# Attention phase: value projection moved to another PSUM bank, with the per-head schedule on TensorE, ScalarE and VectorE rearranged around it

A Trainium2 kernel in raw Bass, reviewed for correctness before it was run.

## The reference

~~~python
import numpy as np
import jax
import jax.numpy as jnp
def _softmax(x, axis=-1):
    return jax.nn.softmax(x, axis=axis)
def _gelu(x):
    return jax.nn.gelu(x, approximate=True)
def _silu(x):
    return jax.nn.silu(x)
def _sigmoid(x):
    return jax.nn.sigmoid(x)
def _layernorm(x, axis=-1, eps=1e-05):
    m = jnp.mean(x, axis=axis, keepdims=True)
    v = jnp.var(x, axis=axis, keepdims=True)
    return (x - m) / jnp.sqrt(v + eps)
def _scatter_add(tgt, idx, src, axis=0):
    return tgt.at[idx].add(src)
def _segment_sum(src, seg, n):
    return jax.ops.segment_sum(src, seg, n)
kernel_name = 'mk_audio_tower_d1_tok_audfeat512_r4_936d05'
def setup_inputs(seed: int=0):
    np.random.seed(seed)
    _w = jnp.asarray
    def _rec_inputs():
        import jax
        import jax.numpy as jnp
        _rk = jax.random.key(seed)
        x = -0.000520686 + 1.00062 * jax.random.normal(jax.random.fold_in(_rk, 1), (64, 32, 250), jnp.float32)
        return x
    x = _rec_inputs()
    def _L0_tok_setup():
        import jax, jax.numpy as jnp
        import numpy as np
        ALPHA = 0.1
        def ewma(y, alpha=ALPHA):
            y_t = jnp.swapaxes(y, 0, 1)
            def step(carry, xt):
                c = alpha * xt + (1.0 - alpha) * carry
                return (c, c)
            _, out = jax.lax.scan(step, y_t[0], y_t[1:])
            out = jnp.concatenate([y_t[:1], out], axis=0)
            return jnp.swapaxes(out, 0, 1)
        key = jax.random.key(seed)
        k1, k2, k3, k4, k5 = jax.random.split(key, 5)
        B, C, T, D = (32, 32, 512, 128)
        x = jax.random.normal(k1, (B, C, T), dtype=jnp.float32)
        W_ve = jax.random.normal(k2, (D, C), dtype=jnp.float32) * (1.0 / np.sqrt(C))
        b_ve = jax.random.normal(k3, (D,), dtype=jnp.float32) * 0.01
        W_lin = jax.random.normal(k4, (D, D), dtype=jnp.float32) * (1.0 / np.sqrt(D))
        b_lin = jax.random.normal(k5, (D,), dtype=jnp.float32) * 0.01
        return {'x': x, 'W_ve': W_ve, 'b_ve': b_ve, 'W_lin': W_lin, 'b_lin': b_lin}
    _L0_tok_all = _L0_tok_setup()
    _L0_tok_in = {k: v for k, v in _L0_tok_all.items() if k in ('W_ve', 'b_ve', 'W_lin', 'b_lin')}
    del _L0_tok_all
    def _L0_attn_setup():
        import jax, jax.numpy as jnp
        import numpy as np
        import math
        B, S, H = (2, 1024, 128)
        NUM_HEADS = 8
        HEAD_DIM = H // NUM_HEADS
        RECENCY_DECAY = 0.9
        key = jax.random.key(seed)
        k1, k2, k3 = jax.random.split(key, 3)
        scale = 1.0 / math.sqrt(H)
        x = jax.random.normal(k1, (B, S, H), dtype=jnp.float32)
        w_qkv = jax.random.normal(k2, (3 * H, H), dtype=jnp.float32) * scale
        w_out = jax.random.normal(k3, (H, H), dtype=jnp.float32) * scale
        b_out = jnp.zeros((H,), dtype=jnp.float32)
        return {'x': x, 'w_qkv': w_qkv, 'w_out': w_out, 'b_out': b_out}
    _L0_attn_all = _L0_attn_setup()
    _L0_attn_in = {k: v for k, v in _L0_attn_all.items() if k in ('w_qkv', 'w_out', 'b_out')}
    del _L0_attn_all
    def _L0_ffn_setup():
        import jax, jax.numpy as jnp
        import numpy as np
        B, S, D = (32, 128, 128)
        E, H, O, K = (8, 512, 128, 2)
        key = jax.random.key(seed)
        ks = jax.random.split(key, 5)
        sc = lambda k, shape, scale: jax.random.normal(k, shape, jnp.float32) * scale
        return {'x': sc(ks[0], (B, S, D), 1.0), 'attn_w': sc(ks[1], (D, 1), 0.05), 'attn_b': jnp.zeros((1,), jnp.float32), 'gate_w': sc(ks[2], (D, E), 0.05), 'gate_b': jnp.zeros((E,), jnp.float32), 'w1': sc(ks[3], (E, D, H), 0.02), 'b1': jnp.zeros((E, H), jnp.float32), 'w2': sc(ks[4], (E, H, O), 0.02), 'b2': jnp.zeros((E, O), jnp.float32)}
    _L0_ffn_all = _L0_ffn_setup()
    _L0_ffn_in = {k: v for k, v in _L0_ffn_all.items() if k in ('attn_w', 'attn_b', 'gate_w', 'gate_b', 'w1', 'b1', 'w2', 'b2')}
    del _L0_ffn_all
    return {'x': x, 'L0_tok_W_ve': _L0_tok_in['W_ve'], 'L0_tok_b_ve': _L0_tok_in['b_ve'], 'L0_tok_W_lin': _L0_tok_in['W_lin'], 'L0_tok_b_lin': _L0_tok_in['b_lin'], 'L0_attn_w_qkv': _L0_attn_in['w_qkv'], 'L0_attn_w_out': _L0_attn_in['w_out'], 'L0_attn_b_out': _L0_attn_in['b_out'], 'L0_ffn_attn_w': _L0_ffn_in['attn_w'], 'L0_ffn_attn_b': _L0_ffn_in['attn_b'], 'L0_ffn_gate_w': _L0_ffn_in['gate_w'], 'L0_ffn_gate_b': _L0_ffn_in['gate_b'], 'L0_ffn_w1': _L0_ffn_in['w1'], 'L0_ffn_b1': _L0_ffn_in['b1'], 'L0_ffn_w2': _L0_ffn_in['w2'], 'L0_ffn_b2': _L0_ffn_in['b2']}
def reference(x, L0_tok_W_ve, L0_tok_b_ve, L0_tok_W_lin, L0_tok_b_lin, L0_attn_w_qkv, L0_attn_w_out, L0_attn_b_out, L0_ffn_attn_w, L0_ffn_attn_b, L0_ffn_gate_w, L0_ffn_gate_b, L0_ffn_w1, L0_ffn_b1, L0_ffn_w2, L0_ffn_b2):
    import jax
    import jax.numpy as jnp
    def _L0_tok_ref(x, W_ve, b_ve, W_lin, b_lin):
        import jax, jax.numpy as jnp
        import numpy as np
        ALPHA = 0.1
        def ewma(y, alpha=ALPHA):
            y_t = jnp.swapaxes(y, 0, 1)
            def step(carry, xt):
                c = alpha * xt + (1.0 - alpha) * carry
                return (c, c)
            _, out = jax.lax.scan(step, y_t[0], y_t[1:])
            out = jnp.concatenate([y_t[:1], out], axis=0)
            return jnp.swapaxes(out, 0, 1)
        xt = jnp.transpose(x, (0, 2, 1))
        B, T, C = xt.shape
        x_diff = jnp.concatenate([jnp.zeros((B, 1, C), dtype=xt.dtype), xt[:, 1:, :] - xt[:, :-1, :]], axis=1)
        x_emb = jnp.einsum('btc,dc->btd', x_diff, W_ve) + b_ve
        x_lr = ewma(x_emb)
        x_rl = jnp.flip(ewma(jnp.flip(x_emb, axis=1)), axis=1)
        x_smooth = (x_lr + x_rl) * 0.5
        return jnp.einsum('btd,ed->bte', x_smooth, W_lin) + b_lin
    def _L0_attn_ref(x, w_qkv, w_out, b_out):
        import jax, jax.numpy as jnp
        import numpy as np
        import math
        B, S, H = (2, 1024, 128)
        NUM_HEADS = 8
        HEAD_DIM = H // NUM_HEADS
        RECENCY_DECAY = 0.9
        batch, seq_len, hidden = x.shape
        nh, hd = (NUM_HEADS, HEAD_DIM)
        qkv = jnp.einsum('bsh,oh->bso', x, w_qkv)
        qkv = qkv.reshape(batch, seq_len, 3, nh, hd)
        q, k, v = jnp.transpose(qkv, (2, 0, 3, 1, 4))
        attn = jnp.einsum('bhqd,bhkd->bhqk', q, k) / math.sqrt(hd)
        pos = jnp.arange(seq_len)[None, :] - jnp.arange(seq_len)[:, None]
        bias = jnp.where(pos <= 0, pos.astype(jnp.float32) * math.log(RECENCY_DECAY), jnp.zeros((), dtype=jnp.float32))
        attn = jax.nn.softmax(attn + bias[None, None, :, :], axis=-1)
        out = jnp.einsum('bhqk,bhkd->bqhd', attn, v).reshape(batch, seq_len, hidden)
        return jnp.einsum('bsh,oh->bso', out, w_out) + b_out
    def _L0_ffn_ref(x, attn_w, attn_b, gate_w, gate_b, w1, b1, w2, b2):
        import jax, jax.numpy as jnp
        import numpy as np
        B, S, D = (32, 128, 128)
        E, H, O, K = (8, 512, 128, 2)
        scores = x @ attn_w + attn_b
        aw = jax.nn.softmax(scores, axis=1)
        pooled = jnp.sum(x * aw, axis=1)
        gates = jax.nn.softmax(pooled @ gate_w + gate_b, axis=-1)
        _, idx = jax.lax.top_k(gates, K)
        mask = jnp.sum(jax.nn.one_hot(idx, E, dtype=gates.dtype), axis=-2)
        g = gates * mask
        g = g / (jnp.sum(g, axis=-1, keepdims=True) + 1e-09)
        h = jax.nn.gelu(jnp.einsum('bsd,edh->ebsh', x, w1) + b1[:, None, None, :], approximate=False)
        eo = jax.nn.gelu(jnp.einsum('ebsh,eho->ebso', h, w2) + b2[:, None, None, :], approximate=False)
        return jnp.einsum('ebso,be->bso', eo, g)
    h = _L0_tok_ref(x, L0_tok_W_ve, L0_tok_b_ve, L0_tok_W_lin, L0_tok_b_lin)
    h = h + _L0_attn_ref(_layernorm(h, axis=-1), L0_attn_w_qkv, L0_attn_w_out, L0_attn_b_out)
    h = h + _L0_ffn_ref(_layernorm(h, axis=-1), L0_ffn_attn_w, L0_ffn_attn_b, L0_ffn_gate_w, L0_ffn_gate_b, L0_ffn_w1, L0_ffn_b1, L0_ffn_w2, L0_ffn_b2)
    return h
_drawn_inputs = setup_inputs
def setup_inputs(seed=0):
    import zlib
    import numpy as np
    out = dict(_drawn_inputs(seed))
    spreads = {'L0_attn_b_out': (0.0, 0.1),
     'L0_ffn_gate_b': (0.0, 0.1),
     'L0_ffn_b1': (0.0, 0.42),
     'L0_ffn_b2': (0.0, 0.1)}
    factors = {'L0_ffn_attn_w': 4.488}
    for name, (base, spread) in spreads.items():
        noise = np.random.default_rng([zlib.crc32(name.encode()), seed]).standard_normal(out[name].shape)
        drawn = base * np.exp(spread * noise) if base else spread * noise
        out[name] = jnp.asarray(drawn.astype(out[name].dtype))
    for name, factor in factors.items():
        out[name] = (out[name] * factor).astype(out[name].dtype)
    return out
~~~

## The kernel before

This version passed the check below.

Parts that the change does not touch are left out, as marked.

~~~python
import math
from contextlib import ExitStack
import numpy as np
import concourse.bass as bass
from concourse import mybir
F32 = mybir.dt.float32
BF16 = mybir.dt.bfloat16
U32 = mybir.dt.uint32
ALU = mybir.AluOpType
ACT = mybir.ActivationFunctionType
AX_X = mybir.AxisListType.X
B, C, T = 64, 32, 250
D = 128
NH, HD = 8, 16
E, HID, TOPK = 8, 512, 2
P = 125
NT = T // P
U = 4
G = B // U
HC = HID // D
VW = HD + 1
RING = 4
ALPHA = 0.1
LAMBDA = -math.log(0.9)
Q_SCALE = 1.0 / (math.sqrt(HD) * LAMBDA)
EPS = 1e-5
ROWS_DOT, ROWS_MAX = 3 * HD, 96
ROW_K, ROW_1, ROW_M = ROWS_MAX, ROWS_MAX + 1, ROWS_MAX + 2
ROWS_ALL = ROWS_MAX + 4
HG = 4
CG = D // HG
# ... lines 32 to 46 left out
class Row:
    def __init__(self, first, u):
        self.first, self.u = first, u
    def plus(self, k):
        carry, u = divmod(self.u + k, U)
        return Row(self.first + U * carry if carry else self.first, u)
    @property
    def static(self):
        return isinstance(self.first, int)
    def count(self, each=1, upto=None):
        upto = each if upto is None else upto
        return self.first * each + (self.u * each + upto)
    @property
    def index(self):
        return self.first + self.u if self.u or self.static else self.first
    @property
    def exists(self):
        return not self.static or 0 <= self.first + self.u < B
    def after(self, k):
        return not self.static or self.first + self.u - k >= 0
def run_pipeline(eng, iteration):
# ... lines 68 to 74 left out
def dma_count(row, each):
    return 16 * each * (row.first // U + 1) if row.static else row.first * (16 * each // U) + 16 * each
def precedes_group(row, u):
    return row.exists and row.u == u and (not row.static or row.first + U < B)
def attention_phase(nc, h_all, xt_all, sg_all, consts, x, W_ve, W_lin_T, b_ve, b_lin, w_qkv_T,
                    w_out_T, b_out, attn_w, gate_w):
    with ExitStack() as ctx:
        def sb(name, shape, dt=F32):
            return ctx.enter_context(nc.sbuf_tensor(name, shape, dt))
        def sem(name):
            return ctx.enter_context(nc.semaphore(name))
        def bank(name):
            return ctx.enter_context(nc.psum_tensor(name, [D, 512], F32))
        ps_s = [bank(f"ps_s{i}") for i in range(2)]
        ps_st = [bank(f"ps_st{i}") for i in range(2)]
        ps_in = bank("ps_in")
        ps_max = ps_in[:, 0:P].bitcast(BF16)[:, 0:P]
        ps_qk = bank("ps_qk")
        ps_o = bank("ps_o")
        ps_tail = bank("ps_tail")
        identf = sb("identf", [D, D])
        identb = sb("identb", [D, D], BF16)
        diag = sb("diag", [D, NT, P], BF16)
        stacks = sb("stacks", [D, RING, 2, NH, T], BF16)
        x_raw = sb("x_raw", [D, T])
        x_diff = sb("x_diff", [D, T])
# ... lines 101 to 106 left out
        b_out_row = sb("b_out_row", [D, D])
        w_att = sb("w_att", [D, 4, D])
        wrf = sb("wrf", [D, 1 + E])
        wrh = sb("wrh", [D, 1 + E], BF16)
        wrl = sb("wrl", [D, 1 + E], BF16)
        power = sb("power", [D, NT])
        h_raw = sb("h_raw", [D, NT, D])
        h_in = sb("h_in", [D, NT, D])
        st1, st2 = sb("st1", [D, NT, 6]), sb("st2", [D, NT, 6])
        mv1, mv2 = sb("mv1", [D, NT, 2]), sb("mv2", [D, NT, 2])
        ve1, ve2 = sb("ve1", [D, 2, NT]), sb("ve2", [D, 2, NT])
        rs1, rs2 = sb("rs1", [D, 2, NT]), sb("rs2", [D, 2, NT])
        xn1, xn2 = sb("xn1", [D, NT, D]), sb("xn2", [D, NT, D])
        x1t = sb("x1t", [D, T])
        parts = sb("parts", [D, 4, T], BF16)
        v_sb = sb("v_sb", [D, RING, NT, NH, VW])
        mx = sb("mx", [D, NH * NT])
        mxp = sb("mxp", [D, 2, NH * NT], BF16)
        mxt = sb("mxt", [2 * NH * NT, P], BF16)
        pt = sb("pt", [D, NH, NT, T])
        o_sb = sb("o_sb", [D, 2, T])
        o_rec = sb("o_rec", [D, NT, NH])
        o_n = sb("o_n", [D, NT, NH, HD])
        ot = sb("ot", [D, T])
        spare = xt_all[:, B - 8:B, :, :].rearrange("p b a t -> p (b a t)").bitcast(F32)
# ... lines 132 to 139 left out
        scratch = [nc.dram_tensor(f"scratch{i}", (4, D, T), BF16, kind="Internal").ap() for i in range(2)]
# ... lines 141 to 147 left out
        s_ends = sem("x_ends")
        (s_emb, s_hraw, s_hin, s_hres, s_st1, s_ag1, s_ve1, s_rp1, s_rs1, s_xn1, s_x1t, s_x1e, s_qk,
         s_qkh, s_qkl, s_v, s_vsb) = (sem(n) for n in (
            "embedded", "embedding_out", "bias_added", "residual_kept", "stats1", "aggr1", "var1",
            "power1", "rstd1", "norm1", "norm1_turned", "norm1_out", "qk_product", "qk_hi", "qk_lo",
            "v_product", "v_out"))
        (s_s, s_max, s_mh, s_ml, s_mt, s_mr, s_st, s_exp, s_pvp) = (sem(n) for n in (
            "scores", "score_max", "max_hi", "max_lo", "max_turned", "max_rows", "scores_t",
            "exp_done", "pv_product"))
        (s_oev, s_oq, s_rec, s_on, s_ot, s_otb, s_prj, s_h2, s_st2, s_ag2, s_ve2, s_rp2, s_rs2, s_xn2,
         s_x2t, s_x2h, s_x2l, s_sg, s_sgo) = (sem(n) for n in (
            "o_out", "o_by_token", "recip", "o_normed", "o_turned", "o_turned_out", "o_projected",
# ... lines 160 to 169 left out
        def _(sp):
# ... lines 171 to 179 left out
            sp.dma_start(w_q_raw, w_qkv_T[:, 0:D]).then_inc(s_w, 16)
            sp.dma_start(w_att[:, 1:3, :], w_qkv_T[:, D:3 * D].rearrange("p (a d) -> p a d", a=2)).then_inc(s_w, 16)
            sp.dma_start(w_att[:, 3, :], w_out_T).then_inc(s_w, 16)
            sp.dma_start(wrf[:, 0:1], attn_w).then_inc(s_w, 16)
            sp.dma_start(wrf[:, 1:1 + E], gate_w).then_inc(s_w, 16)
            sp.wait_ge(s_keep, 2 + 2 * RING)
            def max_rows(row):
                sp.wait_ge(s_mr, row.count())
                sp.dma_start(stacks[ROW_M:ROW_M + 2, row.u, 0, :, :].rearrange("r h (t p) -> r (h t) p", t=NT),
                             mxt[:]).then_inc(s_mrow[row.u], 16)
# ... lines 190 to 199 left out
            def iteration(i):
                emb, new, nxt = i.plus(4), i.plus(3), i.plus(1)
                if new.exists:
                    parts_out(new)
                if nxt.exists:
                    max_rows(nxt)
                if new.exists:
                    stack(new)
                if precedes_group(emb, 0):
                    sp.wait_ge(s_diff, emb.first // U + 1)
# ... lines 210 to 212 left out
        def _(pool):
# ... lines 214 to 218 left out
            def embed_out(row):
                pool.wait_ge(s_hraw, row.count())
                if row.after(1):
                    pool.wait_ge(s_xn1, row.plus(-1).count(NT))
                    pool.wait_ge(s_hres, row.plus(-1).count())
                pool.tensor_tensor(h_in[0:P, :, :], h_raw[0:P, :, :], wide(bias_in[0:P, :]), ALU.add).then_inc(s_hin, 1)
            def keep_residual(row):
                pool.wait_ge(s_hin, row.count())
                pool.tensor_tensor(h_all[0:P, row.index, :].rearrange("p (t d) -> p t d", t=NT), h_in[0:P, :, :],
                                   wide(b_out_row[0:P, :]), ALU.add).then_inc(s_hres, 1)
            def deviation(row, ve, rs, s_var, s_pow, s_rs):
                pool.wait_ge(s_var, row.count(2))
                pool.tensor_tensor(rs[0:P, 0, :], ve[0:P, 0, :], power[0:P, :], ALU.pow).then_inc(s_pow, 1)
                pool.wait_ge(s_pow, row.count())
                pool.tensor_tensor(rs[0:P, 1, :], ve[0:P, 1, :], rs[0:P, 0, :], ALU.mult).then_inc(s_rs, 1)
            def iteration(i):
                emb, done = i.plus(4), i.plus(-2)
                if emb.exists:
                    embed_out(emb)
                if done.exists:
                    deviation(done, ve2, rs2, s_ve2, s_rp2, s_rs2)
                if emb.exists:
                    deviation(emb, ve1, rs1, s_ve1, s_rp1, s_rs1)
                    keep_residual(emb)
            run_pipeline(pool, iteration)
        @block.scalar
        def _(act):
            act.wait_ge(s_pv, 2)
            def embed_out(row):
                act.wait_ge(s_emb, row.count())
                if row.after(1):
                    act.wait_ge(s_hin, row.plus(-1).count())
                act.copy(h_raw[0:P, :, :].rearrange("p t d -> p (t d)"), ps_in[0:P, 0:NT * D]).then_inc(s_hraw, 1)
            def normed(row, src, rs, xn, s_rs, s_turned, s_done):
                act.wait_ge(s_rs, row.count())
                if row.after(1):
                    act.wait_ge(s_turned, row.plus(-1).count())
                for t in range(NT):
                    act.activation(xn[0:P, t, :], src(t), ACT.Identity, bias=rs[0:P, 1, t:t + 1],
                                   scale=rs[0:P, 0, t:t + 1]).then_inc(s_done, 1)
            def norm1_out(row):
                act.wait_ge(s_x1t, row.count())
                if row.after(1):
                    act.wait_ge(s_v, row.plus(-1).count())
                act.copy(x1t[:], ps_in[:, 0:T]).then_inc(s_x1e, 1)
            def qk_hi(row):
                act.wait_ge(s_qk, row.count())
                if row.after(1):
                    act.wait_ge(s_parts[(row.u - 1) % RING], dma_count(row.plus(-1), 1))
                act.copy(parts[:, 1:3, :], ps_qk[:, 0:2 * T].rearrange("p (a t) -> p a t", a=2)).then_inc(s_qkh, 1)
            def v_out(row):
                act.wait_ge(s_v, row.count())
                act.copy(v_sb[0:P, row.u, :, :, 0:HD],
                         ps_in[0:P, 0:NT * D].rearrange("p (t h d) -> p t h d", t=NT, h=NH)).then_inc(s_vsb, 1)
            def exps(row, h):
                act.wait_ge(s_st, row.count(NH, h + 1))
                if h % HG == 0 and row.after(1):
                    act.wait_ge(s_pvp, row.plus(-1).count(2, h // HG + 1))
                act.activation(pt[0:P, h, :, :].rearrange("p a t -> p (a t)"),
                               ps_st[h % 2][0:P, 0:NT * T], ACT.Exp, scale=LAMBDA).then_inc(s_exp, 1)
            def max_out(row):
                act.wait_ge(s_mt, row.count())
                if row.after(1):
                    act.wait_ge(s_mrow[(row.u - 1) % RING], dma_count(row.plus(-1), 1))
                act.copy(mxt[:], ps_max[0:2 * NH * NT, :]).then_inc(s_mr, 1)
            def o_out(row, g):
                act.wait_ge(s_pvp, row.count(2, g + 1))
                if row.after(1):
                    act.wait_ge(s_oq, row.plus(-1).count())
                act.copy(o_sb[:, g, :], ps_o[:, 0:T]).then_inc(s_oev, 1)
            def o_turned_out(row):
                act.wait_ge(s_ot, row.count())
                if row.after(1):
                    act.wait_ge(s_prj, row.plus(-1).count())
                act.copy(ot[:], ps_tail[:, 0:T]).then_inc(s_otb, 1)
            def norm2_hi(row):
                act.wait_ge(s_x2t, row.count())
                act.copy(xt_all[:, row.index, 0, :], ps_qk[:, 0:T]).then_inc(s_x2h, 1)
            def iteration(i):
                emb, new, nxt, old, done = i.plus(4), i.plus(3), i.plus(1), i.plus(-1), i.plus(-2)
                for h in range(NH):
                    if i.exists:
                        exps(i, h)
                    if h == 1 and new.exists:
                        qk_hi(new)
                    if h == 1 and emb.exists:
                        embed_out(emb)
                    if h == 2 and nxt.exists:
                        max_out(nxt)
                    if h == 2 and old.exists:
                        o_out(old, 1)
                    if h == 3 and done.exists:
                        normed(done, lambda t: h_all[0:P, done.index, t * D:(t + 1) * D], rs2, xn2, s_rs2, s_x2t, s_xn2)
                    if h == 4 and new.exists:
                        v_out(new)
                    if h == 5 and done.exists:
                        norm2_hi(done)
                    if h == 5 and emb.exists:
                        normed(emb, lambda t: h_in[0:P, t, :], rs1, xn1, s_rs1, s_x1t, s_xn1)
                    if h == 5 and old.exists:
                        o_turned_out(old)
                    if h == 6 and i.exists:
                        o_out(i, 0)
                    if h == 6 and emb.exists:
                        norm1_out(emb)
            run_pipeline(act, iteration)
        @block.vector
        def _(dve):
            dve.memset(keep[:], 1.0 - ALPHA).then_inc(s_prep, 1)
            dve.memset(x_diff[:, 0:1], 0.0).then_inc(s_prep, 1)
            dve.memset(w_emb[:], 0.0).then_inc(s_prep, 1)
            dve.memset(ps_o[:, 0:T], 0.0).then_inc(s_prep, 1)
            dve.wait_ge(s_const, 32)
            dve.tensor_copy(identb[:], identf[:]).then_inc(s_keep, 1)
            dve.tensor_copy(diag[:].rearrange("p a t -> p (a t)"), const[:, D:D + NT * P]).then_inc(s_keep, 1)
            for which in range(2):
                at = D + NT * P + which * T
                for r in range(RING):
                    dve.tensor_copy(stacks[:, r, which, :, :], wide(const[:, at:at + T], NH)).then_inc(s_keep, 1)
            dve.wait_ge(s_w, 16 * 10)
            dve.tensor_scalar(w_att[:, 0, :], w_q_raw, Q_SCALE, None, ALU.mult).then_inc(s_wv, 1)
            dve.tensor_copy(wrh[:], wrf[:]).then_inc(s_wv, 1)
            dve.wait_ge(s_wv, 2)
            dve.tensor_tensor(wrl[:], wrf[:], wrh[:], ALU.subtract).then_inc(s_wv, 1)
            dve.tensor_scalar(b_ve_wide, identf[:], 0.0, b_ve_col, ALU.mult, ALU.add).then_inc(s_wv, 1)
            dve.wait_ge(s_pw, 1)
            dve.wait_ge(s_prep, 4)
            dve.tensor_tensor(bias_in[:], ps_in[:, D:2 * D], b_lin_row, ALU.add).then_inc(s_pw, 1)
            for q in range(U):
                r = slice(q * C, (q + 1) * C)
                dve.tensor_scalar(w_emb[r, q, :], ps_in[r, 0:D], ALPHA / 2, None, ALU.mult).then_inc(s_pw, 1)
            kept = keep[:].broadcast_to([D, T - 1])
            def differences(group):
                dve.wait_ge(s_x, group * 16 + 16)
                dve.tensor_tensor(x_diff[:, 1:T], x_raw[:, 1:T], x_raw[:, 0:T - 1], ALU.subtract).then_inc(s_diff, 1)
                dve.wait_ge(s_diff, group + 1)
                dve.tensor_scalar(starts[:], x_diff[:, 0:T:T - 1], 1.0 / ALPHA, None, ALU.mult).then_inc(s_ends, 1)
            def average_forward(group):
                dve.wait_ge(s_ends, group * 3 + 1)
                dve.tensor_tensor_scan(x_left[:, 1:T], kept, x_diff[:, 1:T], starts[:, 0:1],
                                       ALU.mult, ALU.add).then_inc(s_scan, 1)
                dve.tensor_copy(x_left[:, 0:1], starts[:, 0:1]).then_inc(s_ends, 1)
# ... lines 361 to 373 left out
            def score_max(row, h):
                dve.wait_ge(s_s, row.count(NH, h + 1))
                if h == 0 and row.after(1):
                    dve.wait_ge(s_ml, row.plus(-1).count())
                dve.tensor_reduce(mx[0:P, h * NT:(h + 1) * NT],
                                  ps_s[h % 2][0:P, 0:NT * T].rearrange("p (a t) -> p a t", a=NT),
                                  AX_X, ALU.max).then_inc(s_max, 1)
            def max_parts(row):
                dve.wait_ge(s_max, row.count(NH))
                if row.after(1):
                    dve.wait_ge(s_mt, row.plus(-1).count())
                dve.tensor_copy(mxp[0:P, 0, :], mx[0:P, :]).then_inc(s_mh, 1)
                dve.wait_ge(s_mh, row.count())
                dve.tensor_tensor(mxp[0:P, 1, :], mx[0:P, :], mxp[0:P, 0, :], ALU.subtract).then_inc(s_ml, 1)
            def stats(row, src, st, s_stat):
                for t in range(NT):
                    dve.bn_stats(st[0:P, t, :], src(t)).then_inc(s_stat, 1)
            def aggregate(row, st, mv, ve, s_agg, s_var):
                for t in range(NT):
                    dve.bn_aggr(mv[0:P, t, :], st[0:P, t, :]).then_inc(s_agg, 1)
                dve.wait_ge(s_agg, row.count(NT))
                dve.tensor_scalar(ve[0:P, 0, :], mv[0:P, :, 1], EPS, None, ALU.add).then_inc(s_var, 1)
                dve.tensor_scalar(ve[0:P, 1, :], mv[0:P, :, 0], -1.0, None, ALU.mult).then_inc(s_var, 1)
            def low(row, dst, psum, hi, s_hi, s_lo):
                dve.wait_ge(s_hi, row.count())
                dve.tensor_tensor(dst, psum, hi, ALU.subtract).then_inc(s_lo, 1)
            def o_normed(row):
                dve.wait_ge(s_oq, row.count())
                o = ps_tail[0:P, :].rearrange("p (t h d) -> p t h d", t=NT, h=NH)
                dve.reciprocal(o_rec[0:P, :, :], o[:, :, :, HD]).then_inc(s_rec, 1)
                dve.wait_ge(s_rec, row.count())
                rec = o_rec[0:P, :, :].rearrange("p t (h o) -> p t h o", o=1).broadcast_to([P, NT, NH, HD])
                dve.tensor_tensor(o_n[0:P, :, :, :], o[:, :, :, 0:HD], rec, ALU.mult).then_inc(s_on, 1)
            def residual(row):
                dve.wait_ge(s_prj, row.count())
                dve.wait_ge(s_hres, row.count())
                h = h_all[0:P, row.index, :]
                dve.tensor_tensor(h, ps_tail[0:P, 0:NT * D], h, ALU.add).then_inc(s_h2, 1)
            def router_out(row):
                dve.wait_ge(s_sg, row.count())
                dve.tensor_copy(sg_all[0:P, row.index, :, :].rearrange("p t e -> p (t e)"),
                                ps_o[0:P, 0:NT * (1 + E)]).then_inc(s_sgo, 1)
            differences(0)
            average_forward(0)
            average_backward(0)
            both_averages(0, None)
            def iteration(i):
                emb, new, mid, nxt, old, done = (i.plus(k) for k in (4, 3, 2, 1, -1, -2))
                for h in range(NH):
                    if h == 0 and done.exists:
                        dve.wait_ge(s_h2, done.count())
                    if h == 1 and done.exists:
                        dve.wait_ge(s_st2, done.count(NT))
                    if h == 4 and emb.exists:
                        dve.wait_ge(s_st1, emb.count(NT))
                    row, g = (nxt, NH - 1) if h == 0 else (mid, h - 1)
                    if row.exists:
                        score_max(row, g)
                    if h == 0 and nxt.exists:
                        max_parts(nxt)
                    if h == 0 and done.exists:
                        stats(done, lambda t: h_all[0:P, done.index, t * D:(t + 1) * D], st2, s_st2)
                    if h == 1 and done.exists:
                        aggregate(done, st2, mv2, ve2, s_ag2, s_ve2)
                    if h == 2 and new.exists:
                        low(new, parts[:, 0:4:3, :], ps_qk[:, 0:2 * T].rearrange("p (a t) -> p a t", a=2),
                            parts[:, 1:3, :], s_qkh, s_qkl)
                    if h == 3 and emb.exists:
                        dve.wait_ge(s_hin, emb.count())
                        stats(emb, lambda t: h_in[0:P, t, :], st1, s_st1)
                    if h == 4 and emb.exists:
                        aggregate(emb, st1, mv1, ve1, s_ag1, s_ve1)
                    if h == 4 and old.exists:
                        o_normed(old)
                    if h == 5 and done.exists:
                        low(done, xt_all[:, done.index, 1, :], ps_qk[:, 0:T], xt_all[:, done.index, 0, :],
                            s_x2h, s_x2l)
                    if h == 7 and old.exists:
                        residual(old)
                    if h == 7 and done.exists:
                        router_out(done)
                    if precedes_group(emb, U - 1):
                        group = emb.first // U + 1
                        if h == 1:
                            differences(group)
                        if h == 3:
                            average_forward(group)
                        if h == 5:
                            average_backward(group)
                        if h == 6:
                            both_averages(group, emb)
            run_pipeline(dve, iteration)
        @block.tensor
        def _(pe):
            pe.wait_ge(s_w, 16 * 10)
            pe.matmul(ps_in[:, 0:D], w_ve_wide, w_linT, start=True, stop=True)
            pe.wait_ge(s_wv, 4)
            pe.matmul(ps_in[:, D:2 * D], b_ve_wide, w_linT, start=True, stop=True).then_inc(s_pw, 1)
            pe.wait_ge(s_pw, 2 + U)
            pe.wait_ge(s_keep, 2 + 2 * RING)
            def embed(row):
                if row.u == 0:
                    pe.wait_ge(s_smooth, row.first // U * 2 + 1)
                if row.after(1):
                    pe.wait_ge(s_x1e, row.plus(-1).count())
                for t in range(NT):
                    last = pe.matmul(ps_in[0:P, t * D:(t + 1) * D], x_sum[:, t * P:(t + 1) * P],
                                     w_emb[:, row.u, :], start=True, stop=True)
                last.then_inc(s_emb, 1)
            def turn(dst, src):
                for t in range(NT):
                    last = pe.transpose(dst[:, t * P:(t + 1) * P], src(t), identf[0:P, 0:P])
                return last
            def turn_norm1(row):
                if row.after(1):
                    pe.wait_ge(s_vsb, row.plus(-1).count())
                pe.wait_ge(s_xn1, row.count(NT))
                turn(ps_in, lambda t: xn1[0:P, t, :]).then_inc(s_x1t, 1)
            def qk(row):
                pe.wait_ge(s_x1e, row.count())
                if row.after(6):
                    pe.wait_ge(s_x2l, row.plus(-6).count())
                elif row.after(1):
                    pe.wait_ge(s_qkl, row.plus(-1).count())
                for a in range(2):
                    last = pe.matmul(ps_qk[:, a * T:(a + 1) * T], w_att[:, a, :], x1t[:], start=True, stop=True)
                last.then_inc(s_qk, 1)
            def values(row):
                if row.after(2):
                    pe.wait_ge(s_mr, row.plus(-2).count())
                elif row.plus(1).exists:
                    pe.wait_ge(s_hraw, row.plus(1).count())
                for t in range(NT):
                    last = pe.matmul(ps_in[0:P, t * D:(t + 1) * D], x1t[:, t * P:(t + 1) * P], w_att[:, 2, :],
                                     start=True, stop=True)
                last.then_inc(s_v, 1)
            def scores(row, h):
                if h == 0:
                    pe.wait_ge(s_stack[row.u], dma_count(row, 4))
                if h >= 2 or row.after(1):
                    pe.wait_ge(s_max, row.count(NH, h - 1))
                for t in range(NT):
                    last = pe.matmul(ps_s[h % 2][0:P, t * T:(t + 1) * T], head(0, row, h, ROWS_MAX, t * P, P),
                                     head(1, row, h, ROWS_MAX, 0, T), start=True, stop=True)
                last.then_inc(s_s, 1)
            def turn_max(row):
                pe.wait_ge(s_ml, row.count())
                if row.plus(3).exists:
                    pe.wait_ge(s_hraw, row.plus(3).count())
                else:
                    pe.wait_ge(s_mr, row.plus(-1).count())
                pe.transpose(ps_max[0:2 * NH * NT, :], mxp[0:P, :, :].rearrange("p a h -> p (a h)"),
                             identb[0:P, 0:P]).then_inc(s_mt, 1)
            def scores_t(row, h):
                if h == 0:
                    pe.wait_ge(s_mrow[row.u], dma_count(row, 1))
                if h >= 2 or row.after(1):
                    pe.wait_ge(s_exp, row.count(NH, h - 1))
                for t in range(NT):
                    dst = ps_st[h % 2][0:P, t * T:(t + 1) * T]
                    pe.matmul(dst, head(1, row, h, ROWS_ALL, t * P, P), head(0, row, h, ROWS_ALL, 0, T),
                              start=True, stop=True)
                    last = pe.matmul(dst[:, t * P:(t + 1) * P], identb[0:P, 0:P], diag[0:P, t, :],
                                     start=False, stop=True, skip_group_check=True)
                last.then_inc(s_st, 1)
            def weigh(row, g):
                pe.wait_ge(s_exp, row.count(NH, HG * (g + 1)))
                if g == 0:
                    pe.wait_ge(s_vsb, row.count())
                    if row.after(1):
                        pe.wait_ge(s_oev, row.plus(-1).count(2))
                elif row.after(2):
                    pe.wait_ge(s_sgo, row.plus(-2).count())
                else:
                    pe.wait_ge(s_oev, row.count(2, 1))
                for k in range(NT):
                    for j in range(HG):
                        last = pe.matmul(ps_o[CG * j:CG * j + VW, 0:T],
                                         v_sb[0:P, row.u, k, HG * g + j, :], pt[0:P, HG * g + j, k, :],
                                         start=(k == 0), stop=(k == NT - 1))
                last.then_inc(s_pvp, 1)
            def turn_to_tokens(row):
                if row.after(1):
                    pe.wait_ge(s_h2, row.plus(-1).count())
                pe.wait_ge(s_oev, row.count(2))
                for t in range(NT):
                    for g in range(2):
                        last = pe.transpose(ps_tail[0:P, (2 * t + g) * D:(2 * t + g + 1) * D],
                                            o_sb[:, g, t * P:(t + 1) * P], identf[:])
                last.then_inc(s_oq, 1)
            def turn_o(row):
                pe.wait_ge(s_on, row.count())
                turn(ps_tail, lambda t: o_n[0:P, t, :, :].rearrange("p h d -> p (h d)")).then_inc(s_ot, 1)
            def project(row):
                pe.wait_ge(s_otb, row.count())
                for t in range(NT):
                    last = pe.matmul(ps_tail[0:P, t * D:(t + 1) * D], ot[:, t * P:(t + 1) * P], w_att[:, 3, :],
                                     start=True, stop=True)
                last.then_inc(s_prj, 1)
            def turn_norm2(row):
                if row.plus(5).exists:
                    pe.wait_ge(s_qkl, row.plus(5).count())
                pe.wait_ge(s_xn2, row.count(NT))
                turn(ps_qk, lambda t: xn2[0:P, t, :]).then_inc(s_x2t, 1)
            def router(row):
                if row.plus(2).exists:
                    pe.wait_ge(s_oev, row.plus(2).count(2, 1))
                else:
                    pe.wait_ge(s_sgo, row.plus(-1).count())
                pe.wait_ge(s_x2l, row.count())
                for t in range(NT):
                    dst = ps_o[0:P, t * (1 + E):(t + 1) * (1 + E)]
                    for n, (part, w) in enumerate(((0, wrh), (0, wrl), (1, wrh))):
                        last = pe.matmul(dst, xt_all[:, row.index, part, t * P:(t + 1) * P], w[:],
                                         start=(n == 0), stop=(n == 2))
                last.then_inc(s_sg, 1)
            def iteration(i):
                emb, new, mid, nxt, old, done = (i.plus(k) for k in (4, 3, 2, 1, -1, -2))
                for h in range(NH):
                    if i.exists:
                        scores_t(i, h)
                    row, g = (nxt, NH - 1) if h == 0 else (mid, h - 1)
                    if row.exists:
                        scores(row, g)
                    if h == 0 and new.exists:
                        qk(new)
                    if h == 0 and emb.exists:
                        embed(emb)
                    if h == 1 and old.exists:
                        weigh(old, 1)
                    if h == 1 and nxt.exists:
                        turn_max(nxt)
                    if h == 3 and new.exists:
                        values(new)
                    if h == 3 and old.exists:
                        turn_to_tokens(old)
                    if h == 4 and i.exists:
                        weigh(i, 0)
                    if h == 4 and done.exists:
                        turn_norm2(done)
                    if h == 5 and old.exists:
                        turn_o(old)
                    if h == 6 and emb.exists:
                        turn_norm1(emb)
                    if h == 7 and old.exists:
                        project(old)
                    if h == 7 and done.exists:
                        router(done)
            run_pipeline(pe, iteration)
def experts_phase(nc, h_all, xt_all, sg_all, consts, attn_b, gate_b, w1, b1, w2, b2, out):
    with ExitStack() as ctx:
        def sb(name, shape, dt=F32):
            return ctx.enter_context(nc.sbuf_tensor(name, shape, dt))
        def sem(name):
            return ctx.enter_context(nc.semaphore(name))
        def bank(name):
            return ctx.enter_context(nc.psum_tensor(name, [D, 512], F32))
        ps_h = [bank(f"ps_h{i}") for i in range(4)]
        ps_e = [bank(f"ps_e{i}") for i in range(2)]
        ps_y = bank("ps_y")
        ps_r = bank("ps_r")
        const = sb("const2", [D, D])
        identf = const[:]
        w1s = sb("w1s", [D, E, 2, HID], BF16)
        w2s = sb("w2s", [D, E, 2, HC, D], BF16)
        w1f = sb("w1f", [D, 2, HID])
        w2f = sb("w2f", [D, 2, HC, D])
        b1f = sb("b1f", [E, HID])
        b2f = sb("b2f", [E, D])
        attn_b_col = sb("attn_b_col", [B, 1])
        gate_b_row = sb("gate_b_row", [B, E])
        ones = sb("ones", [D, D])
        iota = sb("iota", [B, E])
        tok = sb("tok", [B, T])
        tok_e = sb("tok_e", [B, T])
        tok_w = sb("tok_w", [B, T])
        small = sb("small", [B, 16])
# ... lines 651 to 819 left out
        def _(pe):
# ... lines 821 to 851 left out
            def load_choices(s, n):
                place = chosen[0:1, s:s + n] if isinstance(s, int) else chosen[0:1, bass.ds(s, n)]
                return nc.values_load_multi_w_load_instructions(
                    place, engines=[mybir.EngineType.PE], min_val=0, max_val=E - 1,
# ... lines 856 to 884 left out
def at(i):
    return slice(i, i + 1) if isinstance(i, int) else bass.ds(i, 1)
def run_steps(eng, hidden, output, finish=None, load_choices=None):
    def chosen(s, n):
        return [(e,) for e in load_choices(s, n)] if load_choices is not None else [()] * n
    def row(b, first=False, last=False):
        e = chosen(b * 2, TOPK if last else 2 * TOPK)
        for k in range(TOPK):
            if not last:
# ... lines 894 to 906 left out
def bass_audio_tower(nc, consts, x, W_ve, W_lin_T, b_ve, b_lin, w_qkv_T, w_out_T, b_out,
                     attn_w, attn_b, gate_w, gate_b, w1, b1, w2, b2, out):
    with ExitStack() as ctx:
        h_all = ctx.enter_context(nc.sbuf_tensor("h_all", [D, B, NT * D], F32))
        xt_all = ctx.enter_context(nc.sbuf_tensor("xt_all", [D, B, 2, T], BF16))
        sg_all = ctx.enter_context(nc.sbuf_tensor("sg_all", [D, B, NT, 1 + E], F32))
# ... lines 913 to 915 left out
_INS = ["x", "W_ve", "W_lin_T", "b_ve", "b_lin", "w_qkv_T", "w_out_T", "b_out", "attn_w", "attn_b",
        "gate_w", "gate_b", "w1", "b1", "w2", "b2"]
def kernel(x, L0_tok_W_ve, L0_tok_b_ve, L0_tok_W_lin, L0_tok_b_lin, L0_attn_w_qkv, L0_attn_w_out,
# ... lines 919 to 922 left out
    qkv = np.asarray(L0_attn_w_qkv)
    qk = qkv[:2 * D].reshape(2, NH, HD, D).transpose(0, 2, 1, 3).reshape(2 * D, D)
    qkv_T = np.concatenate([qk, qkv[2 * D:]]).T
    laid_out = {
# ... lines 927 to 934 left out
    for name, a in laid_out.items():
        a = np.ascontiguousarray(a)
        arrays[f"in_{name}"] = a
        args.append(nc.dram_tensor(f"in_{name}", a.shape, mybir.dt.from_np(a.dtype), kind="ExternalInput").ap())
    args.append(nc.dram_tensor("out_h", (B, T, D), F32, kind="ExternalOutput").ap())
# ... lines 940 to 943 left out
~~~

## The change

The value product leaves `ps_in`, where it stood in a chain with the embedding, the turned maxima and the first norm's transpose, and goes to `ps_tail`, which is idle early in each iteration. Its waits and those of its bank neighbours are rewritten to match. The freed slack lets the first norm's statistics, scaling and the low halves of q and k run one head step earlier, which shortens the dependent chain per row.

~~~diff
--- before.py
+++ after.py
@@ -268,9 +268,9 @@
                 act.copy(parts[:, 1:3, :], ps_qk[:, 0:2 * T].rearrange("p (a t) -> p a t", a=2)).then_inc(s_qkh, 1)
             def v_out(row):
                 act.wait_ge(s_v, row.count())
                 act.copy(v_sb[0:P, row.u, :, :, 0:HD],
-                         ps_in[0:P, 0:NT * D].rearrange("p (t h d) -> p t h d", t=NT, h=NH)).then_inc(s_vsb, 1)
+                         ps_tail[0:P, 0:NT * D].rearrange("p (t h d) -> p t h d", t=NT, h=NH)).then_inc(s_vsb, 1)
             def exps(row, h):
                 act.wait_ge(s_st, row.count(NH, h + 1))
                 if h % HG == 0 and row.after(1):
                     act.wait_ge(s_pvp, row.plus(-1).count(2, h // HG + 1))
@@ -302,20 +302,20 @@
                     if h == 1 and new.exists:
                         qk_hi(new)
                     if h == 1 and emb.exists:
                         embed_out(emb)
-                    if h == 2 and nxt.exists:
-                        max_out(nxt)
                     if h == 2 and old.exists:
                         o_out(old, 1)
+                    if h == 2 and new.exists:
+                        v_out(new)
+                    if h == 3 and nxt.exists:
+                        max_out(nxt)
                     if h == 3 and done.exists:
                         normed(done, lambda t: h_all[0:P, done.index, t * D:(t + 1) * D], rs2, xn2, s_rs2, s_x2t, s_xn2)
-                    if h == 4 and new.exists:
-                        v_out(new)
+                    if h == 4 and emb.exists:
+                        normed(emb, lambda t: h_in[0:P, t, :], rs1, xn1, s_rs1, s_x1t, s_xn1)
                     if h == 5 and done.exists:
                         norm2_hi(done)
-                    if h == 5 and emb.exists:
-                        normed(emb, lambda t: h_in[0:P, t, :], rs1, xn1, s_rs1, s_x1t, s_xn1)
                     if h == 5 and old.exists:
                         o_turned_out(old)
                     if h == 6 and i.exists:
                         o_out(i, 0)
@@ -423,9 +423,9 @@
                     if h == 0 and done.exists:
                         dve.wait_ge(s_h2, done.count())
                     if h == 1 and done.exists:
                         dve.wait_ge(s_st2, done.count(NT))
-                    if h == 4 and emb.exists:
+                    if h == 3 and emb.exists:
                         dve.wait_ge(s_st1, emb.count(NT))
                     row, g = (nxt, NH - 1) if h == 0 else (mid, h - 1)
                     if row.exists:
                         score_max(row, g)
@@ -434,15 +434,15 @@
                     if h == 0 and done.exists:
                         stats(done, lambda t: h_all[0:P, done.index, t * D:(t + 1) * D], st2, s_st2)
                     if h == 1 and done.exists:
                         aggregate(done, st2, mv2, ve2, s_ag2, s_ve2)
-                    if h == 2 and new.exists:
+                    if h == 1 and new.exists:
                         low(new, parts[:, 0:4:3, :], ps_qk[:, 0:2 * T].rearrange("p (a t) -> p a t", a=2),
                             parts[:, 1:3, :], s_qkh, s_qkl)
-                    if h == 3 and emb.exists:
+                    if h == 2 and emb.exists:
                         dve.wait_ge(s_hin, emb.count())
                         stats(emb, lambda t: h_in[0:P, t, :], st1, s_st1)
-                    if h == 4 and emb.exists:
+                    if h == 3 and emb.exists:
                         aggregate(emb, st1, mv1, ve1, s_ag1, s_ve1)
                     if h == 4 and old.exists:
                         o_normed(old)
                     if h == 5 and done.exists:
@@ -453,9 +453,9 @@
                     if h == 7 and done.exists:
                         router_out(done)
                     if precedes_group(emb, U - 1):
                         group = emb.first // U + 1
-                        if h == 1:
+                        if h == 2:
                             differences(group)
                         if h == 3:
                             average_forward(group)
                         if h == 5:
@@ -484,10 +484,10 @@
                 for t in range(NT):
                     last = pe.transpose(dst[:, t * P:(t + 1) * P], src(t), identf[0:P, 0:P])
                 return last
             def turn_norm1(row):
-                if row.after(1):
-                    pe.wait_ge(s_vsb, row.plus(-1).count())
+                if row.after(3):
+                    pe.wait_ge(s_mr, row.plus(-3).count())
                 pe.wait_ge(s_xn1, row.count(NT))
                 turn(ps_in, lambda t: xn1[0:P, t, :]).then_inc(s_x1t, 1)
             def qk(row):
                 pe.wait_ge(s_x1e, row.count())
@@ -498,14 +498,14 @@
                 for a in range(2):
                     last = pe.matmul(ps_qk[:, a * T:(a + 1) * T], w_att[:, a, :], x1t[:], start=True, stop=True)
                 last.then_inc(s_qk, 1)
             def values(row):
-                if row.after(2):
-                    pe.wait_ge(s_mr, row.plus(-2).count())
-                elif row.plus(1).exists:
-                    pe.wait_ge(s_hraw, row.plus(1).count())
-                for t in range(NT):
-                    last = pe.matmul(ps_in[0:P, t * D:(t + 1) * D], x1t[:, t * P:(t + 1) * P], w_att[:, 2, :],
+                if row.after(5):
+                    pe.wait_ge(s_h2, row.plus(-5).count())
+                elif row.after(1):
+                    pe.wait_ge(s_vsb, row.plus(-1).count())
+                for t in range(NT):
+                    last = pe.matmul(ps_tail[0:P, t * D:(t + 1) * D], x1t[:, t * P:(t + 1) * P], w_att[:, 2, :],
                                      start=True, stop=True)
                 last.then_inc(s_v, 1)
             def scores(row, h):
                 if h == 0:
@@ -552,9 +552,11 @@
                                          v_sb[0:P, row.u, k, HG * g + j, :], pt[0:P, HG * g + j, k, :],
                                          start=(k == 0), stop=(k == NT - 1))
                 last.then_inc(s_pvp, 1)
             def turn_to_tokens(row):
-                if row.after(1):
+                if row.plus(4).exists:
+                    pe.wait_ge(s_vsb, row.plus(4).count())
+                else:
                     pe.wait_ge(s_h2, row.plus(-1).count())
                 pe.wait_ge(s_oev, row.count(2))
                 for t in range(NT):
                     for g in range(2):
@@ -600,12 +602,12 @@
                     if h == 0 and emb.exists:
                         embed(emb)
                     if h == 1 and old.exists:
                         weigh(old, 1)
-                    if h == 1 and nxt.exists:
+                    if h == 2 and new.exists:
+                        values(new)
+                    if h == 2 and nxt.exists:
                         turn_max(nxt)
-                    if h == 3 and new.exists:
-                        values(new)
                     if h == 3 and old.exists:
                         turn_to_tokens(old)
                     if h == 4 and i.exists:
                         weigh(i, 0)
~~~

## The check

The check is the build for the chip, then a run in the instruction-level simulator with its race detector on. The run must end, and the outputs must be finite and agree with the reference within bounds. The ways it can end:

A. it passes
B. a data race: two accesses to the same memory (SBUF, PSUM or DRAM) that nothing orders, a PSUM bank conflict among them
C. a semaphore race: a wait that different increments can meet, or an increment or clear that is not ordered with a wait and can change what the wait sees
D. deadlock or hang: instructions wait on each other for ever, whether the build finds the cycle, the simulator stops, or the run times out
E. NaN or inf turns up in an output or on the way
F. wrong values: finite, but they differ from the reference by more than the check allows
G. a read of memory that was never written or still holds another tile's data, or an access out of bounds
H. the build refuses the kernel: no space, an operand or instruction that the hardware rules do not allow, or a check of the builder such as low-precision accumulation
I. the chip stops the program with an error

## The review, before the run

Notation: iteration i has emb=i+4, new=i+3, mid=i+2, nxt=i+1, old=i-1, done=i-2.

**`ps_tail` (new tenant, highest risk).** The PE order per iteration is `values(new)` at h2, `turn_to_tokens(old)` at h3, `turn_o(old)` at h5 and `project(old)` at h7.
- `values` waits `s_h2` for row-5. Since new-5 = done, this is the last reader (`residual`) of the previous iteration.
- Rows 1 to 4 wait `s_vsb` of row-1. At new=4, i=1, old=0 and no `residual` has run yet, so that suffices. Row 5 is the first with done=0. Row 0 needs no wait, because setup never touches this bank.
- `turn_to_tokens` waits `s_vsb` for row+4 = new, so `v_out` has finished reading. Rows 60 to 63 have no row+4 and fall back to `s_h2` of row-1.
- The PE's earlier wait in `values` still orders `turn_to_tokens` behind `residual(done)`.
- `o_normed`, `o_turned_out` and `residual` keep their handshakes, so two engines never share the bank. That matters because two engines accessing one bank and quadrant at the same time is an error in the Trainium skill's "PSUM — Partial Sum Buffer".

**`ps_in`.** The order is `embed(emb)`, `turn_max(nxt)`, `turn_norm1(emb)`.
- `embed` waits `s_x1e` of new. `turn_max` waits `s_hraw` of nxt+3 = emb.
- `turn_norm1` waits `s_mr` of emb-3 = nxt. For emb 0 to 2 no maximum exists, and `s_xn1` already implies that `embed_out` finished.
- Tail, i=60: `turn_max(61)` waits `s_mr` of row 60, while `norm1_out(63)` read the bank late in i=59. `qk(63)` earlier on the PE waits `s_x1e` for row 63, which closes it.

**`v_sb` ring.** `v_out(new)` overwrites the slot of new-4 = old. `weigh(old, 1)` reads that slot at h1 of this same iteration. In the ScalarE body `o_out(old, 1)` still stands before `v_out(new)` at h2 and waits `s_pvp` for both halves. `values(new)` also follows that `weigh` on the PE. Safe.

**`parts`, `ps_qk`, stacks.** `low(new)` moves to h1 but still waits `s_qkh`. `qk_hi` waits for the previous row's DMA out of `parts`. `score_max(mid, 0)` still precedes `low` on VectorE, so any order that the scratch buffers take from `s_stack` through the scores survives. `turn_norm2` still waits `s_qkl` of new.

**First norm.** `stats(emb)` at h2 follows the `s_hin` wait. The `s_st1` wait moved to h3 together with `aggregate(emb)`. `normed(emb)` at h4 follows `normed(done)` at h3, so Pool's wait on `s_xn1` of emb-1 still covers reuse of `rs2` as well as `rs1` and `h_in`. `x1t` is protected by the `s_v` wait in `norm1_out`.

**`differences` at h2.** It stays before `average_forward` (h3), and `s_x` and `s_diff` counts are unchanged. The SP wait on `s_diff` refers to a group finished one iteration earlier.

**Deadlock.** Tracing the forward edges:
- PE h2 needs ScalarE h1 (`s_hraw`), VectorE h0 (`s_ml`) and the previous iteration's `residual`.
- PE h3 needs ScalarE h2, which needs `values`, placed before `turn_max` on the PE.
- ScalarE h3 needs `turn_max` (PE h2) and Pool's `deviation(done)`, fed by VectorE h1.
- ScalarE h4 needs VectorE h3 through Pool; VectorE h3 needs the PE's h3 scores and `s_hin`.
- PE h6 needs ScalarE h3 and h4.
- SP takes `s_qkl` (VectorE h1) before `s_mr` (ScalarE h3), matching its program order.

No edge points forward in every direction, so there is no cycle. The fill (i=-4 to 2) and drain (i=60 to 65) show the same.

**Counts, shapes, numerics.** Each changed wait names a semaphore that one engine raises once per row. The `values` output and the `v_out` view are identical apart from the bank, and each product is its own start/stop group. The arithmetic is unchanged. Loop offsets such as -5 and +4 resemble the existing -6 and +5.

Least trusted place: the `values`/`turn_to_tokens` pair at the pipeline's ends, with boundary rows 4, 5 and 60. They work out.

A 91%, B 4%, C 1%, D 2%, E 0.3%, F 0.7%, G 0.5%, H 0.4%, I 0.1%

Forecast: A

## The result

The version passed the check.

## Which parts matter

Each of these was run through the same check:

- the change without its part at lines 272 to 272 (from `ps_in[0:P, 0:NT * D].rearrange("p (t h d) -> p t h d", t=NT, h=NH)).th`) of the kernel before: failed with a data race ("PsumBankConflict: PSUM bank conflict (core 0): Activation READ(ps_in) and the earlier PE WRITE(ps_in) both use PSUM bank 4, partitions 0-31, and nothing orders them: the earlier instruction is PE instruction #49 and engine Activation is only synchronized with PE instructions through #48. Two engines may not access one 2048-byte PSUM bank within the same 32-partition quadrant at the same time, reads included and whether or not their bytes overlap (here partitions 0-31 on PE and 0-124 on Activation): the bank is one single-ported RAM per partition and the ")
- the change without its part at lines 457 to 489 (from `if h == 1:`) of the kernel before: passed the check
- the change without its part at lines 502 to 507 (from `if row.after(2):`) of the kernel before: read memory that it had not written, or went out of bounds ("RuntimeError: Attempt to read data for psum tensor ps_tail (id: 8) accessed memory that's uninitialized")

## Why

**The move itself.** The product and its reader had to change bank together, and two runs decide this.

- With `v_out` left on `ps_in`, the race detector reported a bank conflict between "Activation READ(ps_in) and the earlier PE WRITE(ps_in)", with partitions 0-31 on PE. Among the `ps_in` writers shown, only `turn_max` writes that range: `ps_max[0:2 * NH * NT, :]` is 2·8·2 = 32 rows. `v_out` waits only for `s_v`, and `turn_max(nxt)` now follows `values(new)` on PE, so that read had nothing against it.
- With `values` left in its old form, `v_out` read a `ps_tail` that nothing had filled: "accessed memory that's uninitialized".

**`ps_tail`, next writer.** `turn_to_tokens(old)` overwrites the bank one head step after `values(new)`. What holds it back is `pe.wait_ge(s_vsb, row.plus(4).count())`, and old+4 is new.

Its other wait, `s_oev`, comes from `o_out(old, 1)`, which stands before `v_out(new)` on ScalarE and so does not cover that read. Keeping only the former `s_h2` wait of row-1 would leave ScalarE's read beside a PE write (not run).

**`ps_tail`, previous reader.** `values` waits `pe.wait_ge(s_h2, row.plus(-5).count())`, and new-5 is done, whose `residual` ran at h7 of the iteration before. With -4 in place of -5, the waiter would be `values(new)` at PE h2. The holder would be `residual(old)` at VectorE h7, which needs `project(old)` at PE h7, behind the waiter. That is a deadlock (not run).

Rows 1 to 4 come before any `residual` and take `s_vsb` of row-1. Rows 60 to 63 have no row+4, and `turn_to_tokens` falls back to `s_h2`.

**`ps_in` before `turn_norm1`.** The new wait is `pe.wait_ge(s_mr, row.plus(-3).count())`. The run without the part at lines 457 to 489, which restores the `s_vsb` wait and puts `differences` back at h1, also passed. So neither edit is needed for this check.

The code shows why: `pe.wait_ge(s_xn1, row.count(NT))` waits for `normed(emb)` at ScalarE h4. That stands behind `max_out(nxt)` at h3, and ScalarE's queue is in order.

**`v_sb` ring.** new and old share a slot, since new = old + 4 and `RING` is 4. `weigh(old, 1)` precedes `values(new)` on PE, and `v_out` waits `s_v`. The `s_pvp` wait in `o_out(old, 1)` covers it a second time.

**First norm, one step earlier.** `stats(emb)`, the `s_st1` wait and `aggregate(emb)` moved together. Leaving the wait at h4 would have let `bn_aggr` at h3 read `st1` with no semaphore between (not run).

**Not settled.** No run isolates the `s_h2` and `s_vsb` waits on `ps_tail`; the part at lines 502 to 507 mixes waits with the destination. The `s_h2` wait may be redundant in the steady state: at PE h2, `scores(mid, 1)` already waits for `score_max(nxt, 7)`, which follows that `residual` on VectorE. The body of `run_pipeline` is left out, and no run shows whether the schedule got faster.

## On a chip

The pass covers the orderings that the simulator and its race detector model. By the Trainium skill's "PSUM — Partial Sum Buffer", a PSUM bank overlap they missed can end a chip run with an error status, wrong data or both, since the hardware does not arbitrate. No chip run or timing is shown, so any gain from the new schedule is open.

## The review in hindsight

The forecast was right. The deciding step was pairing the new tenant with both neighbours: "`turn_to_tokens` waits `s_vsb` for row+4 = new, so `v_out` has finished reading", and new-5 = done for the previous reader, with the boundary rows worked out.

One omission and two small flaws remain. The omission: on `ps_in` the review relied on `s_mr` and used `s_xn1` only for rows 0 to 2. Yet `s_xn1` of emb sits behind `max_out(nxt)` on ScalarE for every row from 3 on, and the run with the old `s_vsb` wait passed.

"Each changed wait names a semaphore that one engine raises once per row" is not true of the moved `s_st1` wait: `stats` raises it `NT` = 2 times per row. The wait counts `emb.count(NT)`, so nothing breaks.

For `rs2` the review leaned on Pool's `s_xn1` wait, which is absent once emb no longer exists, from i=60. There `low(done)` at VectorE h5 of the previous iteration, waiting `s_x2h`, closes the gap, because `norm2_hi` follows `normed(done)` on ScalarE.

## What to carry to other kernels

When a product moves to another PSUM bank, list that bank's writers and readers in engine order. Then check that the next writer waits for the new reader and the new writer waits for the last old reader. Move the matmul's destination and the reader's view together: the runs show that either half alone fails, one with a bank conflict and one with an uninitialized read. A wait that can be restored to its old form without failing is not necessarily wrong; in-order work on the other engine may already supply the ordering.
